# A change to a kernel

A Trainium2 kernel in raw Bass. Each change is traced through the code before it is run; then its result is given, and at the end why.

## The inputs

From the reference program:

~~~python
kernel_name = 'mk_metaformer_d2_conv_nhwc128_3f5a04'
~~~

The reference program's inputs, by name, type and shape:

~~~text
x: float32 [32, 56, 56, 128]
L0_conv_rpb_table: float32 [169, 4]
L0_conv_w_qkv: float32 [384, 128]
L0_conv_w_proj: float32 [128, 128]
L0_conv_b_proj: float32 [128]
L0_ffn_router_w: float32 [128, 8]
L0_ffn_router_b: float32 [8]
L0_ffn_expert_w: float32 [8, 128, 128]
L0_ffn_expert_b: float32 [8, 128]
L1_conv_Wf: float32 [128, 260]
L1_conv_bf: float32 [260]
L1_conv_k0: float32 [3, 3, 1, 128]
L1_conv_k1: float32 [5, 5, 1, 128]
L1_conv_k2: float32 [7, 7, 1, 128]
L1_conv_Wh: float32 [128, 128]
L1_conv_bh: float32 [128]
L1_conv_gamma: float32 [128]
L1_conv_beta: float32 [128]
L1_conv_Wp: float32 [128, 128]
L1_conv_bp: float32 [128]
L1_ffn_W: float32 [128, 128]
L1_ffn_V: float32 [128, 128]
L1_ffn_gamma: float32 [128]
L1_ffn_beta: float32 [128]
~~~

## The kernel

This version passes the check below. Parts that the changes do not touch are left out, as marked.

~~~python
from contextlib import ExitStack
import concourse.bass as bass
from concourse import mybir
F32 = mybir.dt.float32
ALU = mybir.AluOpType
ACT = mybir.ActivationFunctionType
AX = mybir.AxisListType
P = 128
C = 128
IMG = 56
PIX = IMG * IMG
WS = 7
# ... lines 13 to 28 left out
    def val(self, scale=1, plus=0):
        return self.loop * (self.unroll * scale) + (self.off * scale + plus)
    def slot(self, n):
        assert self.unroll % n == 0
        return self.off % n
# ... lines 34 to 48 left out
def hold(eng, sem, value, ticks):
    eng.wait_ge(sem, value)
    eng.sem_inc(ticks, 1)
# ... lines 52 to 54 left out
    def sb(self, name, shape):
        return self.ctx.enter_context(self.nc.sbuf_tensor(f"{self.name}_{name}", shape, F32))
    def ps(self, name, shape):
        return self.ctx.enter_context(self.nc.psum_tensor(f"{self.name}_{name}", shape, F32))
    def sem(self, name):
        self.used.append(self.ctx.enter_context(self.nc.semaphore(f"{self.name}_{name}")))
        return self.used[-1]
    def sems(self, name, n):
        return [self.sem(f"{name}{i}") for i in range(n)]
    def clear(self):
        with self.nc.Block() as block:
            @block.gpsimd
            def _(pool):
                for sem in self.used:
                    pool.sem_clear(sem)
    def block(self):
        self.ctx.callback(self.clear)
        return self.ctx.enter_context(self.nc.Block())
def dram(ap, offset, dims):
    return bass.AP(ap.tensor, offset, [list(d) for d in dims])
def row_to_all(ap, n, offset=0):
    return dram(ap, offset, [(0, P), (1, n)])
def attention_stage(nc, B, x_win, w_qkv_t, w_proj_t, b_proj, rpb_rev, shift_mask, ident, x1):
    N = B * 8
    PAIRS, W = 4, 8
    SCALE = float(HD) ** -0.5
    EPS = 1e-6
    U = 8
    S = Stage(nc, "att")
    with S.ctx:
        idn = S.sb("idn", [P, P])
        wqkv = S.sb("wqkv", [C, 3 * C])
        wproj = S.sb("wproj", [C, C])
        bproj = S.sb("bproj", [P, C])
        halfneg = S.sb("halfneg", [P, PAIRS])
        mask = S.sb("mask", [P, 2, PAIRS * WTOK])
        bias = S.sb("bias", [P, 2, HEADS, PAIRS * WTOK])
        relb = S.sb("relb", [P, HEADS, WTOK])
        xin = S.sb("xin", [P, 8, PAIRS, C])
# ... lines 94 to 99 stand in the diff
        kT = S.sb("kT", [C, W * WTOK])
        vv = S.sb("vv", [P, 2, W, 2 * HD])
        sc = S.sb("sc", [P, PAIRS * HEADS, 64])
        pr = S.sb("pr", [P, PAIRS * HEADS, 64])
        mx = S.sb("mx", [P, PAIRS * HEADS])
        sm = S.sb("sm", [P, PAIRS * HEADS])
        rs = S.sb("rs", [P, PAIRS * HEADS])
        prT = S.sb("prT", [P, 2, PAIRS, P])
        oT = S.sb("oT", [C, W, 64])
        x1s = S.sb("x1s", [P, 2, PAIRS, C])
        rel_dram = nc.dram_tensor("rel_dram", (HEADS, WTOK, WTOK), F32).ap()
        psc = S.ps("psc", [P, HEADS, BANK])
        pf = S.ps("pf", [P, 2, BANK])
        pb = S.ps("pb", [P, 2, BANK])
        const_in = S.sem("const_in")
        ticks = S.sem("ticks")
        rel_in, rel_spread = S.sem("rel_in"), S.sem("rel_spread")
        zeroed_v = S.sem("zeroed_v")
        zeroed_p = S.sem("zeroed_p")
        rel_zero = S.sem("rel_zero")
        bias_built = S.sem("bias_built")
        x_in = S.sems("x_in", 8)
        stats_part = S.sem("stats_part")
# ... lines 123 to 129 stand in the diff
        xT_out, q_out, k_out, v_out = (S.sem(f"{n}_out") for n in ("xT", "q", "k", "v"))
        scored = S.sem("scored")
        biased = S.sem("biased")
        maxed = S.sem("maxed")
        shifted = S.sem("shifted")
        exped = S.sem("exped")
        summed = S.sem("summed")
        inverted = S.sem("inverted")
        probs = S.sem("probs")
        turned = S.sems("turned", 2)
        prT_out = S.sems("prT_out", 2)
        attended = S.sem("attended")
        oT_out = S.sem("oT_out")
        projected = S.sem("projected")
        x1_ready = S.sem("x1_ready")
        x1_out = S.sems("x1_out", 2)
        block = S.block()
        @block.sync
        def _(sp):
            for dst, src in ((idn[:], ident), (wqkv[:], w_qkv_t), (wproj[:], w_proj_t),
                             (bproj[:], row_to_all(b_proj, C)), (mask[:], shift_mask)):
                sp.dma_start(dst, src).then_inc(const_in, 16)
            SIDE = 2 * WS - 1
            for h in range(HEADS):
                for r1 in range(WS):
                    off = h * SIDE * SIDE + (WS - 1 - r1) * SIDE + WS - 1
                    sp.dma_start(dram(rel_dram, (h * WTOK + r1 * WS) * WTOK, [(WS, WS), (WTOK, WS), (1, WS)]),
                                 dram(rpb_rev, off, [(SIDE, WS), (-1, WS), (1, WS)])).then_inc(rel_spread, 16)
            sp.wait_ge(rel_spread, 16 * HEADS * WS)
            sp.wait_ge(rel_zero, 1)
            for base in (0, 64):
                sp.dma_start(relb[base:base + WTOK, :, :],
                             dram(rel_dram, 0, [(WTOK, WTOK), (WTOK * WTOK, HEADS), (1, WTOK)])).then_inc(rel_in, 16)
            def load(n):
                s = n.slot(8)
                for odd in range(2):
                    src = dram(x_win, n.val(W * WTOK * C, odd * WTOK * C),
                               [(C, WTOK), (2 * WTOK * C, PAIRS), (1, C)])
                    sp.dma_start(xin[odd * 64:odd * 64 + WTOK, s, :, :], src).then_inc(x_in[s], 16)
            def step(n, first, last):
                if first == 0:
                    for k in range(6):
                        load(n + k)
                if last < -6:
                    if first >= 2:
                        hold(sp, x1_ready, n.val(1, -1), ticks)
                    load(n + 6)
                hold(sp, x1_ready, n.val(1, 1), ticks)
                for pair in range(PAIRS):
                    for odd in range(2):
                        off = n.val(WS * IMG * C, (2 * pair + odd) * WS * C)
                        sp.dma_start(dram(x1, off, [(IMG * C, WS), (C, WS), (1, C)]),
                                     x1s[odd * 64:odd * 64 + WTOK, n.slot(2), pair, :]).then_inc(x1_out[n.slot(2)], 16)
            sp.wait_ge(zeroed_p, 8)
            run_steps(sp, N, U, step, 6)
            for s in range(2):
                sp.wait_ge(x1_out[s], 16 * W * ((N + 1 - s) // 2))
        @block.gpsimd
        def _(pool):
            for s in range(8):
                pool.memset(xin[:, s, :, :], 0.0).then_inc(zeroed_p, 1)
            pool.memset(halfneg[:], -0.5).then_inc(zeroed_p, 1)
            pool.memset(oT[:], 0.0).then_inc(zeroed_p, 1)
            pool.memset(pr[:], 0.0).then_inc(zeroed_p, 1)
            pool.wait_ge(zeroed_p, 11)
            pool.wait_ge(const_in, 80)
            def norm(n):
# ... lines 197 to 209 stand in the diff
                                   bproj[:].unsqueeze(1).to_broadcast([P, PAIRS, C]), ALU.add).then_inc(bproj_added, 1)
            def step(n, first, last):
                if first == 0:
                    norm(n)
                    norm(n + 1)
                if last < -2:
                    if first >= 2:
                        pool.wait_ge(xT_out, n.val(1, -1))
                        pool.sem_inc(ticks, 1)
                    norm(n + 2)
            run_steps(pool, N, U, step)
        @block.scalar
        def _(act):
            def copy(out, in_):
                return act.activation(out, in_, ACT.Copy)
            def tokens(n):
                act.wait_ge(f0_full, n.val(2, 1))
                copy(xnT[:].rearrange("c (w t) -> c w t", t=WTOK),
                     pf[:, 0, :].rearrange("c (w t) -> c w t", t=64)[:, :, 0:WTOK]).then_inc(xT_out, 1)
            def qk(n):
                act.wait_ge(f1_full, n.val(2, 1))
                act.activation(qT[:], pf[:, 1, 0:W * WTOK], ACT.Copy, scale=SCALE).then_inc(q_out, 1)
                act.wait_ge(f0_full, n.val(2, 2))
                copy(kT[:], pf[:, 0, 0:W * WTOK]).then_inc(k_out, 1)
            def values(n):
                act.wait_ge(f1_full, n.val(2, 2))
                copy(vv[:, n.slot(2), :, :].rearrange("t w c -> t (w c)"), pf[:, 1, :]).then_inc(v_out, 1)
            def probs_by_key(n):
                for half in range(2):
                    act.wait_ge(turned[half], n.val(1, 1))
                    copy(prT[:, half, :, :].rearrange("t q i -> t (q i)"), pb[:, half, :]).then_inc(prT_out[half], 1)
            def exp(n):
                act.wait_ge(shifted, n.val(1, 1))
                act.activation(pr[:, :, 0:WTOK], sc[:, :, 0:WTOK], ACT.Exp).then_inc(exped, 1)
# ... lines 244 to 268 left out
        def _(dve):
# ... lines 270 to 275 left out
            for kind in range(2):
                for h in range(HEADS):
                    dve.tensor_tensor(bias[:, kind, h, :].rearrange("p (q j) -> p q j", j=WTOK),
                                      mask[:, kind, :].rearrange("p (q j) -> p q j", j=WTOK),
                                      relb[:, h, :].unsqueeze(1).to_broadcast([P, PAIRS, WTOK]),
                                      ALU.add).then_inc(bias_built, 1)
            def layer_stats(n):
                a, s = n.slot(4), n.slot(8)
                dve.wait_ge(x_in[s], n.turn(8, 32, 32))
                for t in range(PAIRS):
                    dve.bn_stats(stat[:, a, t, :], xin[:, s, t, :]).then_inc(stats_part, 1)
                hold(dve, stats_part, n.val(PAIRS, PAIRS), ticks)
                for t in range(PAIRS):
                    ins = dve.bn_aggr(mv[:, a, t, :], stat[:, a, t, :])
                ins.then_inc(stats, 1)
            def softmax_front(n, kind):
                dve.wait_ge(scored, n.val(1, 1))
                dve.tensor_tensor(sc[:].rearrange("p (q h) j -> p h q j", h=HEADS)[:, :, :, 0:WTOK],
                                  psc[:, :, 0:PAIRS * WTOK].rearrange("p h (q j) -> p h q j", j=WTOK),
                                  bias[:, kind, :, :].rearrange("p h (q j) -> p h q j", j=WTOK), ALU.add).then_inc(biased, 1)
# ... lines 296 to 298 left out
                dve.tensor_tensor(sc[:, :, 0:WTOK], sc[:, :, 0:WTOK],
                                  mx[:].unsqueeze(2).to_broadcast([P, HEADS * PAIRS, WTOK]),
                                  ALU.subtract).then_inc(shifted, 1)
            def softmax_back(n):
                dve.wait_ge(exped, n.val(1, 1))
                dve.tensor_reduce(sm[:], pr[:, :, 0:WTOK], AX.X, ALU.add).then_inc(summed, 1)
# ... lines 305 to 307 left out
                dve.tensor_tensor(pr[:, :, 0:WTOK], pr[:, :, 0:WTOK],
                                  rs[:].unsqueeze(2).to_broadcast([P, HEADS * PAIRS, WTOK]),
                                  ALU.mult).then_inc(probs, 1)
            def residual(n, first):
# ... lines 312 to 315 left out
                dve.tensor_tensor(x1s[:, n.slot(2), :, :].rearrange("p q c -> p (q c)"), pb[:, 1, :],
                                  xin[:, n.slot(8), :, :].rearrange("p q c -> p (q c)"), ALU.add).then_inc(x1_ready, 1)
            dve.wait_ge(bias_built, 2 * HEADS)
            def step(n, first, last):
# ... lines 320 to 324 left out
                if last < -3:
                    if first >= 1:
                        dve.wait_ge(normed, n.val())
                        dve.sem_inc(ticks, 1)
# ... lines 329 to 336 left out
        def _(pe):
# ... lines 338 to 340 left out
            def turn(n, first):
                pe.wait_ge(normed, n.val(1, 1))
                if first >= 1:
                    pe.wait_ge(k_out, n.val())
                for t in range(PAIRS):
                    ins = pe.transpose(pf[:, 0, t * P:(t + 1) * P], xn[:, n.slot(4), t, :], idn[:])
# ... lines 347 to 361 left out
            def scores(n, first):
# ... lines 363 to 365 left out
                for pair in range(PAIRS):
# ... lines 367 to 373 left out
            def turn_probs(n, first):
# ... lines 375 to 377 left out
                for half in range(2):
                    if half == 1 and first >= 1:
                        hold(pe, x1_ready, n.val(), ticks)
                    for pair in range(PAIRS):
# ... lines 382 to 397 left out
            def project(n):
                pe.wait_ge(oT_out, n.val(1, 1))
                for pair in range(PAIRS):
# ... lines 401 to 427 left out
def expert_stage(nc, B, x1, router_w, router_b, expert_w, expert_b, erank, ident, x2):
    T = 7
# ... lines 430 to 436 left out
    TP = 5
    U = 6
    S = Stage(nc, "moe")
    with S.ctx:
# ... lines 441 to 447 left out
        xin = S.sb("xin", [P, 3, T, C])
        stat = S.sb("stat", [P, 2, T, 6])
        mv = S.sb("mv", [P, 2, T, 2])
        rstd = S.sb("rstd", [P, 2, T])
        nmean = S.sb("nmean", [P, 2, T])
        xn = S.sb("xn", [P, 2, T, C])
# ... lines 454 to 476 left out
        ticks = S.sem("ticks")
# ... lines 478 to 481 left out
        eps_added, rstd_done, normed = S.sem("eps_added"), S.sem("rstd_done"), S.sem("normed")
        nmean_done, normed_act = S.sem("nmean_done"), S.sem("normed_act")
# ... lines 484 to 496 left out
        @block.sync
        def _(sp):
            for dst, src in ((idn[:], ident), (wr[:], router_w), (br[:], row_to_all(router_b, E)),
                             (we[:], dram(expert_w, 0, [(C, C), (C * C, E), (1, C)])),
                             (be[:], expert_b), (rank[:], erank)):
                sp.dma_start(dst, src).then_inc(const_in, 16)
            def load(n):
                sp.dma_start(xin[:, n.slot(3), :, :], dram(x1, n.val(GROUP * C), [(T * C, P), (1, T * C)]))\
                  .then_inc(x_in[n.slot(3)], 16)
            def step(n, first, last):
                if first == 0:
                    for k in range(min(3, N)):
                        load(n + k)
                if last < -3:
                    hold(sp, acc_begun[1], n.val(1, 1), ticks)
                    load(n + 3)
                hold(sp, mixed, n.val(T, T), ticks)
                sp.dma_start(dram(x2, n.val(GROUP * C), [(T * C, P), (1, T * C)]), acc[:, n.slot(3), :, :])\
                  .then_inc(x2_out[n.slot(3)], 16)
            run_steps(sp, N, U, step, 4)
            for s in range(3):
                sp.wait_ge(x2_out[s], 16 * ((N + 2 - s) // 3))
        @block.gpsimd
        def _(pool):
            pool.memset(halfneg[:], -0.5).then_inc(filled, 1)
            pool.wait_ge(filled, 1)
            def scale(n, first):
                a = n.slot(2)
                if first >= 2:
                    hold(pool, normed_act, n.val(1, -1), ticks)
                hold(pool, stats, n.val(1, 1), ticks)
                pool.tensor_scalar(rstd[:, a, :], mv[:, a, :, 1], EPS, None, ALU.add).then_inc(eps_added, 1)
                pool.wait_ge(eps_added, n.val(1, 1))
                pool.tensor_tensor(rstd[:, a, :], rstd[:, a, :], halfneg[:], ALU.pow).then_inc(rstd_done, 1)
# ... lines 531 to 539 stand in the diff
                pool.tensor_tensor(paired[:, b, :, :], scaled[:, b, 0:2, :], scaled[:, b, 2:4, :], ALU.add)\
                    .then_inc(paired_ready, 1)
            def join(n, t, first):
                b = (n.off * T + t) % 2
                if first >= 1 or t >= 2:
                    hold(pool, mixed, n.val(T, t - 1), ticks)
                pool.wait_ge(paired_ready, n.val(T, t + 1))
                pool.tensor_tensor(others[:, b, :], paired[:, b, 0, :], paired[:, b, 1, :], ALU.add)\
                    .then_inc(others_ready, 1)
            def step(n, first, last):
                if first == 0:
                    for k in range(2):
                        scale(n + k, k)
                        for t in range(TP):
                            norm(n + k, t)
                for t in range(T):
                    pair(n, t, first)
                    if 1 <= t <= TP and last < -2:
                        norm(n + 2, t - 1)
                    join(n, t, first)
                    if t == 0 and last < -2:
                        scale(n + 2, first + 2)
                        hold(pool, turned[1], n.val(1, 1), ticks)
            run_steps(pool, N, U, step, 4)
        @block.scalar
        def _(act):
            def front(n, first):
                if first >= 1:
                    act.wait_ge(mixed, n.val(T, -T))
                for b, (t0, t1) in enumerate(HALVES):
                    act.wait_ge(turned[b], n.val(1, 1))
                    act.activation(xnT[:, n.slot(2), t0:t1, :], px[:, b, 0:(t1 - t0) * P], ACT.Copy).then_inc(xT_out[b], 1)
            def norm(n):
                a = n.slot(2)
                hold(act, nmean_done, n.val(1, 1), ticks)
                for t in range(TP, T):
                    ins = act.activation(xn[:, a, t, :], xin[:, n.slot(3), t, :], ACT.Identity,
                                         bias=nmean[:, a, t:t + 1], scale=rstd[:, a, t:t + 1])
# ... lines 578 to 585 left out
            def pick(n, t, first):
                b = (n.off * T + t) % 2
                if first >= 1 or t >= 2:
                    act.wait_ge(paired_ready, n.val(T, t - 1))
                    act.sem_inc(ticks, 1)
                act.wait_ge(expert_done, n.val(T, t + 1))
                for e in range(4):
                    g = gate[:, n.slot(2), t, 4 + e:5 + e]
                    ins = act.activation(scaled[:, b, e, :], pe_out[:, b, 1, e * C:(e + 1) * C], ACT.Identity, scale=g)
                ins.then_inc(scaled_ready, 1)
            def step(n, first, last):
                if first == 0:
                    norm(n)
                    norm(n + 1)
                    front(n, 0)
                    second_weight(n)
                    gates(n)
                for t in range(T):
                    pick(n, t, first)
                    if last < -1:
                        if t == 0:
                            front(n + 1, first)
                        if t == 3:
                            second_weight(n + 1)
                        if t == 5:
                            gates(n + 1)
                    if t == 4 and last < -2:
                        norm(n + 2)
            run_steps(act, N, U, step, 4)
        @block.vector
        def _(dve):
            dve.wait_ge(const_in, CONSTS)
            def layer_stats(n, t0, t1):
                a, s = n.slot(2), n.slot(3)
                if t0 == 0:
                    hold(dve, x_in[s], n.turn(3, 16, 16), ticks)
                for t in range(t0, t1):
                    dve.bn_stats(stat[:, a, t, :], xin[:, s, t, :]).then_inc(stats_part, 1)
# ... lines 624 to 630 stand in the diff
                hold(dve, stats_part, n.val(T, T), ticks)
                for t in range(T):
                    ins = dve.bn_aggr(mv[:, a, t, :], stat[:, a, t, :])
                ins.then_inc(stats, 1)
            ranks = rank[:].unsqueeze(1).to_broadcast([P, T, E])
            def wide(x):
                return x.unsqueeze(2).to_broadcast([P, T, E])
            def route(n, k):
                if k == 0:
                    dve.wait_ge(logits_made, n.val(1, 1))
                    ins = dve.tensor_tensor(logit[:], pr[:, 0:T * E].rearrange("p (t e) -> p t e", e=E),
                                            br[:].unsqueeze(1).to_broadcast([P, T, E]), ALU.add)
                    ins.then_inc(routing, 1)
                    return
                if k == 13:
                    hold(dve, second_ready, n.val(1, 1), ticks)
                dve.wait_ge(routing, n.val(ROUTE_OPS, k))
                i = 0 if k <= 6 else 1
                x, at = (logit, rest)[i], (1, 7)[i]
                if k == at:
                    ins = dve.tensor_reduce(best[:, i, :], x[:], AX.X, ALU.max)
                elif k == at + 1:
                    ins = dve.tensor_tensor(hit[:, i, :, :], x[:], wide(best[:, i, :]), ALU.is_equal)
                elif k == at + 2:
                    ins = dve.tensor_tensor(ranked[:, i, :, :], hit[:, i, :, :], ranks, ALU.mult)
                elif k == at + 3:
                    ins = dve.tensor_reduce(top[:, i, :], ranked[:, i, :, :], AX.X, ALU.max)
                elif k == at + 4:
                    ins = dve.tensor_tensor(one[:, i, :, :], ranked[:, i, :, :], wide(top[:, i, :]), ALU.is_equal)
                elif k == 6:
                    ins = dve.scalar_tensor_tensor(out=rest[:], in0=one[:, 0, :, :], scalar=NOT_CHOSEN,
                                                   in1=logit[:], op0=ALU.mult, op1=ALU.add)
                elif k == 12:
                    ins = dve.tensor_tensor(gap[:], best[:, 1, :], best[:, 0, :], ALU.subtract)
                elif k == 13:
                    ins = dve.tensor_scalar(total[:], second[:], 1.0, None, ALU.add)
                elif k == 14:
                    ins = dve.reciprocal(share[:, 0, :], total[:])
                elif k == 15:
                    ins = dve.tensor_tensor(share[:, 1, :], share[:, 0, :], second[:], ALU.mult)
                elif k in (16, 17):
                    ins = dve.tensor_tensor(part[:, k - 16, :, :], one[:, k - 16, :, :], wide(share[:, k - 16, :]), ALU.mult)
                else:
                    ins = dve.tensor_tensor(gate[:, n.slot(2), :, :], part[:, 0, :, :], part[:, 1, :, :], ALU.add)
# ... lines 675 to 679 left out
            def begin(n, first):
                if first >= 2:
                    dve.wait_ge(x2_out[n.slot(3)], n.turn(3, 16))
                for b, (t0, t1) in enumerate(HALVES):
                    dve.wait_ge(bias_made[b], n.val(1, 1))
                    dve.tensor_tensor(acc[:, n.slot(3), t0:t1, :],
                                      px[:, b, 0:(t1 - t0) * C].rearrange("p (t c) -> p t c", c=C),
                                      xin[:, n.slot(3), t0:t1, :], ALU.add).then_inc(acc_begun[b], 1)
            MIX = 4
            def gated(n, t, e, into, start=False):
                g = gate[:, n.slot(2), t, e:e + 1]
                src = pe_out[:, (n.off * T + t) % 2, 0, e * C:(e + 1) * C]
                if start:
                    dve.tensor_scalar(into, src, g, None, ALU.mult).then_inc(mixing, 1)
                else:
                    dve.scalar_tensor_tensor(out=into, in0=src, scalar=g, in1=into, op0=ALU.mult, op1=ALU.add)\
# ... lines 696 to 709 left out
                route_between(n, t, 2, more)
                hold(dve, mixing, n.val(T * MIX, MIX * t + 1), ticks)
                gated(n, t, 3, odd[:, b, :])
                route_between(n, t, 3, more)
                if first >= 1 or t >= 1:
                    add_others(n, t - 1)
                route_between(n, t, 4, more)
                hold(dve, mixing, n.val(T * MIX, MIX * t + 2), ticks)
                gated(n, t, 2, acc[:, n.slot(3), t, :])
                route_between(n, t, 5, more)
            def tile_of(n, t):
                m, u = (n, t) if t >= 0 else (n - 1, T - 1)
                return acc[:, m.slot(3), u, :], (n.off * T + t) % 2
            def add_odd(n, t):
                a, b = tile_of(n, t)
                hold(dve, mixing, n.val(T * MIX, MIX * (t + 1)), ticks)
                dve.tensor_tensor(a, a, odd[:, b, :], ALU.add).then_inc(joined, 1)
            def add_others(n, t):
                a, b = tile_of(n, t)
                hold(dve, joined, n.val(T, t + 1), ticks)
                dve.wait_ge(others_ready, n.val(T, t + 1))
                dve.tensor_tensor(a, a, others[:, b, :], ALU.add).then_inc(mixed, 1)
            def step(n, first, last):
                if first == 0:
                    for k in range(3):
                        if k >= 1:
                            negate(n + k - 1)
                        if k == 2:
                            hold(dve, normed, n.val(TP, TP), ticks)
                        layer_stats(n + k, 0, T)
                        layer_stats_end(n + k)
                    for k in range(ROUTE_OPS):
                        route(n, k)
                    begin(n, 0)
                more = last < -1
                for t in range(T):
                    mix(n, t, first, more)
                    if last < -2 and t == 2:
                        negate(n + 2)
                    if last < -3 and t == 5:
                        hold(dve, normed, n.val(TP, 2 * TP), ticks)
                        layer_stats(n + 3, 0, 4)
                    if last < -3 and t == 6:
                        layer_stats(n + 3, 4, T)
                if more:
                    begin(n + 1, first + 1)
                else:
                    add_odd(n, T - 1)
                    add_others(n, T - 1)
                if last < -3:
                    layer_stats_end(n + 3)
            run_steps(dve, N, U, step, 4)
        @block.tensor
        def _(pe):
            pe.wait_ge(const_in, CONSTS)
            def turn(n, first):
                hold(pe, normed_act, n.val(1, 1), ticks)
                pe.wait_ge(normed, n.val(TP, TP))
                for b, (t0, t1) in enumerate(HALVES):
                    if first >= 1:
                        pe.wait_ge(acc_begun[b], n.val())
                    for t in range(t0, t1):
                        ins = pe.transpose(px[:, b, (t - t0) * P:(t - t0 + 1) * P], xn[:, n.slot(2), t, :], idn[:])
                    ins.then_inc(turned[b], 1)
            def logits(n, first):
                pe.wait_ge(xT_out[1], n.val(1, 1))
                if first >= 1:
                    pe.wait_ge(routing, n.val(ROUTE_OPS))
                for t in range(T):
                    ins = pe.matmul(pr[:, t * E:(t + 1) * E], xnT[:, n.slot(2), t, :], wr[:], start=True, stop=True)
                ins.then_inc(logits_made, 1)
            def turn_gates(n):
                pe.wait_ge(routing, n.val(ROUTE_OPS, ROUTE_OPS))
                for b, (t0, t1) in enumerate(HALVES):
                    for t in range(t0, t1):
# ... lines 785 to 823 left out
ODD = IMG // 2 + 1
EVEN = IMG // 2
# ... lines 826 to 842 left out
def focal_input_stage(nc, B, x2, Wf, bf, edge_mask, ident, q, c0, gates):
    EPS = 1e-6
    OUT = 2 * C + 4
    CH = 4
# ... lines 847 to 852 left out
    S = Stage(nc, "foc")
    with S.ctx:
# ... lines 855 to 860 left out
        xin = S.sb("xin", [P, 2, ODD, C])
        stat = S.sb("stat", [P, CH, 6])
        mv = S.sb("mv", [P, 4, CH, 2])
        rstd = S.sb("rstd", [P, 4, CH])
        nmean = S.sb("nmean", [P, 4, CH])
        xn = S.sb("xn", [P, 2, 4, C])
# ... lines 867 to 871 left out
        py = S.ps("py", [P, 2, 2, BANK])
        ticks = S.sem("ticks")
# ... lines 874 to 878 left out
        stats_part, stats, eps_added, rstd_done = (S.sem(f"{k}") for k in ("stats_part", "stats", "eps_added", "rstd_done"))
        nmean_done = S.sem("nmean_done")
        normed, turned, xT_out = S.sem("normed"), S.sem("turned"), S.sem("xT_out")
# ... lines 882 to 893 left out
        def _(sp):
# ... lines 895 to 897 left out
            def step(n, first, last):
                m, c = image(n)
                s = m.slot(2)
                if first == 0:
                    for k in range(2):
                        load_rolled(sp, xin[:, k, :, :], ROW, x2, m + k, ODD_ROWS, x_in[k])
                if c < NCH - 1:
                    return
                if last < -NCH - 1:
                    hold(sp, normed, n.val(1, 1), ticks)
                    load_rolled(sp, xin[:, s, :, :], ROW, x2, m + 2, ODD_ROWS, x_in[s])
# ... lines 909 to 927 left out
        def _(pool):
            for s in range(2):
                pool.memset(xin[:, s, :, :], 0.0).then_inc(zeroed, 1)
# ... lines 931 to 933 left out
            def scale(n, first):
                a, tn = n.slot(4), CHUNKS[n.off % NCH][1]
                if first >= 4:
                    hold(pool, normed, n.val(1, -3), ticks)
                hold(pool, stats, n.val(1, 1), ticks)
                pool.tensor_scalar(rstd[:, a, 0:tn], mv[:, a, 0:tn, 1], EPS, None, ALU.add).then_inc(eps_added, 1)
                pool.wait_ge(eps_added, n.val(1, 1))
                pool.tensor_tensor(rstd[:, a, 0:tn], rstd[:, a, 0:tn], halfneg[:, 0:tn], ALU.pow).then_inc(rstd_done, 1)
            def add_bias(n):
# ... lines 943 to 946 left out
                pool.tensor_tensor(x, x, bias[:, 0:C].unsqueeze(1).to_broadcast([P, tn, C]), ALU.add).then_inc(q_biased, 1)
# ... lines 948 to 956 left out
        def _(act):
            act.wait_ge(const_in, 64)
            def normalise(n, first):
                m, c = image(n)
                t0, tn = CHUNKS[c]
                act.wait_ge(nmean_done, n.val(1, 1))
                if first >= 2:
                    act.sem_inc(ticks, 1)
                    act.wait_ge(turned, n.val(1, -1))
                for t in range(tn):
                    ins = act.activation(xn[:, n.slot(2), t, :], xin[:, m.slot(2), t0 + t, :], ACT.Identity,
                                         bias=nmean[:, n.slot(4), t:t + 1], scale=rstd[:, n.slot(4), t:t + 1])
                ins.then_inc(normed, 1)
            def turned_out(n, first):
                tn = CHUNKS[n.off % NCH][1]
                act.wait_ge(turned, n.val(1, 1))
                if first >= 2:
                    act.sem_inc(ticks, 1)
                    act.wait_ge(made, n.val(2, -2))
                act.activation(xnT[:, n.slot(2), 0:tn * P], px[:, n.slot(2), 0:tn * P], ACT.Copy).then_inc(xT_out, 1)
            def step(n, first, last):
# ... lines 978 to 986 left out
                if c == 0 and first >= 2 * NCH:
                    act.wait_ge(q_out[m.slot(2)], m.turn(2, 32))
                    act.sem_inc(ticks, 1)
# ... lines 990 to 994 left out
        def _(dve):
            dve.wait_ge(const_in, 64)
            for k in range(4):
                dve.tensor_scalar(cbias[:, k, :], bias[:, C:2 * C], edge[:, k:k + 1], None, ALU.mult).then_inc(cbias_built, 1)
            dve.wait_ge(cbias_built, 4)
            def layer_stats(n):
# ... lines 1001 to 1004 left out
                for t in range(tn):
                    ins = dve.bn_stats(stat[:, t, :], xin[:, m.slot(2), t0 + t, :])
                ins.then_inc(stats_part, 1)
                hold(dve, stats_part, n.val(1, 1), ticks)
                for t in range(tn):
                    ins = dve.bn_aggr(mv[:, n.slot(4), t, :], stat[:, t, :])
                ins.then_inc(stats, 1)
            def negate(n):
                a, tn = n.slot(4), CHUNKS[n.off % NCH][1]
                hold(dve, rstd_done, n.val(1, 1), ticks)
                dve.scalar_tensor_tensor(out=nmean[:, a, 0:tn], in0=mv[:, a, 0:tn, 0], scalar=-1.0, in1=rstd[:, a, 0:tn],
                                         op0=ALU.mult, op1=ALU.mult).then_inc(nmean_done, 1)
            def step(n, first, last):
# ... lines 1018 to 1031 left out
                for y, t, tn, up, value in pairs(n):
                    dve.wait_ge(made, value)
                    version = 0 if t == 0 else (3 if tn == 1 else 1)
                    dve.tensor_tensor(cs[:, s, :, t:t + tn, :].rearrange("p g j c -> p j g c"),
                                      py[:, y, 0:tn, C:2 * C].rearrange("p j (g c) -> p j g c", c=QUAD),
                                      cbias[:, version:version + tn, :].rearrange("p j (g c) -> p j g c", c=QUAD),
                                      ALU.add).then_inc(ctx_read, up)
                    dve.tensor_tensor(gs[:, s, :, t:t + tn].rearrange("p l j -> p j l"), py[:, y, 0:tn, 2 * C:OUT],
                                      bias[:, 2 * C:OUT].unsqueeze(1).to_broadcast([P, tn, 4]), ALU.add)\
# ... lines 1041 to 1043 left out
        def _(pe):
            pe.wait_ge(const_in, 64)
            def turn(n, first):
                tn = CHUNKS[n.off % NCH][1]
                hold(pe, normed, n.val(1, 1), ticks)
                if first >= 2:
                    hold(pe, xT_out, n.val(1, -1), ticks)
                for t in range(tn):
                    ins = pe.transpose(px[:, n.slot(2), t * P:(t + 1) * P], xn[:, n.slot(2), t, :], idn[:])
# ... lines 1053 to 1069 left out
def convolution_stage(nc, B, c0, gates, kernels, gap_mask, ctx_all):
# ... lines 1071 to 1077 left out
    S = Stage(nc, "conv")
    with S.ctx:
# ... lines 1080 to 1100 left out
        ticks = S.sem("ticks")
# ... lines 1102 to 1168 left out
        def _(pool):
# ... lines 1170 to 1174 left out
            def step(n, first, last):
                pool.wait_ge(activated[1], n.val(1, 1))
                if first >= 1:
                    pool.sem_inc(ticks, 1)
                    pool.wait_ge(combined, n.val())
                pool.tensor_tensor(g2[:], c2[:, n.slot(2), :, 2:2 + EVEN], gate[:, 1, :, :], ALU.mult).then_inc(gated2, 1)
            run_steps(pool, N, U, step, AHEAD)
        @block.scalar
        def _(act):
# ... lines 1184 to 1190 left out
            def gelu(k, n, first):
# ... lines 1192 to 1194 left out
                if first >= slots:
                    act.sem_inc(ticks, 1)
                    act.wait_ge((gated1, gated2, gated3)[k], n.val(1, 1 - slots))
                    if k < 2:
                        act.sem_inc(ticks, 1)
                        act.wait_ge(convolved[k + 1], n.val(1, 1 - slots))
                    else:
                        act.sem_inc(ticks, 1)
# ... lines 1203 to 1208 left out
            def average(n, first):
                act.wait_ge(averaged, n.val(1, 1))
                if first >= 1:
                    act.sem_inc(ticks, 1)
# ... lines 1213 to 1233 left out
        def _(dve):
            dve.wait_ge(const_in, 32)
            def products(n, first):
                s = n.slot(2)
                dve.wait_ge(activated[2], n.val(1, 1))
                dve.tensor_reduce(pooled[:], c3[:, s, :, :], AX.X, ALU.add).then_inc(pooled_part, 1)
                if first >= 1:
                    dve.wait_ge(combined, n.val())
                dve.tensor_tensor(g3[:], c3[:, s, :, :], gate[:, 2, :, :], ALU.mult).then_inc(gated3, 1)
                dve.wait_ge(gated3, n.val(1, 1))
                dve.sem_inc(ticks, 1)
                dve.wait_ge(gated1, n.val(1, 1))
                dve.tensor_tensor(g3[:], g3[:], g1[:], ALU.add).then_inc(summed, 1)
            def first_gate(n, first):
                dve.wait_ge(activated[0], n.val(1, 1))
                if first >= 1:
                    dve.sem_inc(ticks, 1)
                    dve.wait_ge(summed_glob, n.val())
                dve.tensor_tensor(g1[:], c1[:, n.slot(4), :, 1:1 + EVEN], gate[:, 0, :, :], ALU.mult).then_inc(gated1, 1)
            def combine(n, first):
# ... lines 1254 to 1256 left out
                dve.sem_inc(ticks, 1)
                dve.wait_ge(summed, n.val(1, 1))
                dve.tensor_tensor(g1[:], gate[:, 3, :, :], glob[:].unsqueeze(2).to_broadcast([P, B, EVEN]),
                                  ALU.mult).then_inc(gglob, 1)
                dve.wait_ge(gglob, n.val(1, 1))
                dve.tensor_tensor(g3[:], g3[:], g1[:], ALU.add).then_inc(summed_glob, 1)
                dve.wait_ge(summed_glob, n.val(1, 1))
                if first >= 2 * PER and n.off % PER == 0:
                    dve.sem_inc(ticks, 1)
                    dve.wait_ge(stored[s], g.turn(2, 16))
                dve.sem_inc(ticks, 1)
                dve.wait_ge(gated2, n.val(1, 1))
                dve.tensor_tensor(out[:, s, :, n.off % PER, :], g3[:], g2[:], ALU.add).then_inc(combined, 1)
# ... lines 1270 to 1277 left out
        def _(pe):
# ... lines 1279 to 1306 left out
            def average(n, first):
                if first >= 1:
                    pe.wait_ge(glob_ready, n.val())
                    pe.sem_inc(ticks, 1)
# ... lines 1311 to 1326 left out
def focal_output_stage(nc, B, ctx_all, q, x2, Wh, bh, gamma, beta, Wp, bp, ident, x3, gram):
    TOK = 2 * IMG
    CH = 4
# ... lines 1330 to 1334 left out
    S = Stage(nc, "mod")
    with S.ctx:
# ... lines 1337 to 1349 left out
        xin = S.sb("xin", [TOK, 2, EVEN, C])
# ... lines 1351 to 1356 left out
        mv = S.sb("mv", [TOK, 2, 2, CH, 2])
        rstd = S.sb("rstd", [TOK, 2, 2, CH])
        nmean = S.sb("nmean", [TOK, 2, 2, CH])
# ... lines 1360 to 1365 left out
        ticks = S.sem("ticks")
# ... lines 1367 to 1373 left out
        eps_added, rstd_done, nmean_done = S.sems("eps_added", 2), S.sems("rstd_done", 2), S.sems("nmean_done", 2)
# ... lines 1375 to 1382 left out
        def _(sp):
# ... lines 1384 to 1396 left out
            def load_x(m):
                load_rolled(sp, xin[:, m.slot(2), :, :], IMG, x2, m, EVEN_ROWS, x_in[m.slot(2)])
            def step(n, first, last):
# ... lines 1400 to 1404 left out
                if c == NCH - 1:
# ... lines 1406 to 1410 left out
                    sp.dma_start(dram(x3, m.val(PIX * C), [(C, TOK), (TOK * C, EVEN), (1, C)]),
                                 xin[:, m.slot(2), :, :]).then_inc(x3_out[m.slot(2)], 16)
# ... lines 1413 to 1423 left out
        def _(pool):
# ... lines 1425 to 1429 left out
            def rsqrt(n, which, eps, first):
# ... lines 1431 to 1433 left out
                r = rstd[:, which, n.slot(2), :]
                pool.tensor_scalar(r, mv[:, which, n.slot(2), :, 1], eps, None, ALU.add).then_inc(eps_added[which], 1)
                pool.wait_ge(eps_added[which], n.val(1, 1))
                pool.tensor_tensor(r, r, halfneg[0:TOK, :], ALU.pow).then_inc(rstd_done[which], 1)
            def add_bias(n):
# ... lines 1439 to 1441 left out
                x = xin[:, m.slot(2), CH * c:CH * c + CH, :]
                pool.tensor_tensor(x, x, brow[0:TOK, :].unsqueeze(1).to_broadcast([TOK, CH, C]), ALU.add)\
# ... lines 1444 to 1459 left out
        def _(act):
# ... lines 1461 to 1468 left out
            def norm_y(n, first):
                act.wait_ge(nmean_done[0], n.val(1, 1))
                if first >= 2:
                    act.sem_inc(ticks, 1)
                    act.wait_ge(y_turned, n.val(1, -1))
                b = n.slot(2)
                for t in range(CH):
                    ins = act.activation(yn[:, b, t, :], y[:, b, t, :], ACT.Identity,
                                         bias=nmean[:, 0, b, t:t + 1], scale=rstd[:, 0, b, t:t + 1])
                ins.then_inc(y_normed, 1)
            def norm_z(n, first):
                m, c = image(n)
                act.wait_ge(nmean_done[1], n.val(1, 1))
                if first >= 2:
                    act.sem_inc(ticks, 1)
                    act.wait_ge(gram_added, n.val(1, -1))
                b = n.slot(2)
                for t in range(CH):
                    ins = act.activation(z[:, b, t, 0:C], xin[:, m.slot(2), CH * c + t, :], ACT.Identity,
                                         bias=nmean[:, 1, b, t:t + 1], scale=rstd[:, 1, b, t:t + 1])
# ... lines 1489 to 1510 left out
        def _(dve):
            dve.wait_ge(const_in, CONSTS)
            dve.wait_ge(filled, 3)
            dve.tensor_scalar(bmat[:], bmat[:], bcol[:], None, ALU.mult).then_inc(beta_wide, 1)
            dve.tensor_scalar(wpg[:], wp[:], gcol[:], None, ALU.mult).then_inc(scaled, 1)
            dve.wait_ge(bias_made, 1)
            dve.tensor_tensor(brow[:], pm[:, 0, 0:C], bpr[:], ALU.add).then_inc(bias_built, 1)
# ... lines 1518 to 1521 left out
            def statistics_end(n, which):
                hold(dve, parts[which], n.val(1, 1), ticks)
                for t in range(CH):
                    ins = dve.bn_aggr(mv[:, which, n.slot(2), t, :], stat[:, which, t, :])
                ins.then_inc(stats[which], 1)
            def negate(n, which):
                b = n.slot(2)
                hold(dve, rstd_done[which], n.val(1, 1), ticks)
                dve.scalar_tensor_tensor(out=nmean[:, which, b, :], in0=mv[:, which, b, :, 0], scalar=-1.0,
                                         in1=rstd[:, which, b, :], op0=ALU.mult, op1=ALU.mult)\
                   .then_inc(nmean_done[which], 1)
            def add_bh(n, first):
# ... lines 1534 to 1537 left out
                dve.tensor_tensor(y[:, b, :, :], pm[0:TOK, b, :].rearrange("p (t c) -> p t c", c=C),
                                  bhr[0:TOK, :].unsqueeze(1).to_broadcast([TOK, CH, C]), ALU.add).then_inc(biased, 1)
            def multiply_q(n):
# ... lines 1541 to 1545 left out
                dve.tensor_tensor(y[:, b, :, :], y[:, b, :, :], qin[:, m.slot(2), CH * c:CH * c + CH, :], ALU.mult)\
# ... lines 1547 to 1550 left out
            def x_chunk(n):
                m, c = image(n)
                return xin[:, m.slot(2), CH * c:CH * c + CH, :]
            def residual(n):
# ... lines 1555 to 1557 left out
                dve.tensor_tensor(x, pz[0:TOK, n.slot(2), :].rearrange("p (t c) -> p t c", c=C), x, ALU.add)\
# ... lines 1559 to 1657 left out
def recurrent_stage(nc, B, x3, gram, W, w_t, v_t, gamma, beta, ident, out):
# ... lines 1659 to 1661 left out
    SUB = 4
    TT = TC // SUB
    ROWS = TT * B
# ... lines 1665 to 1667 left out
    S = Stage(nc, "rec")
    with S.ctx:
# ... lines 1670 to 1684 left out
        xin = S.sb("xin", [ROWS, 4, SUB, C])
        stat = S.sb("stat", [ROWS, SUB, 6])
        mv = S.sb("mv", [ROWS, 2, SUB, 2])
        rstd = S.sb("rstd", [ROWS, 2, SUB])
        xn = S.sb("xn", [ROWS, 2, SUB, C])
# ... lines 1690 to 1697 left out
        ticks = S.sem("ticks")
# ... lines 1699 to 1701 left out
        stats_part, stats, eps_added, rstd_done, normed = (S.sem(k) for k in ("stats_part", "stats", "eps_added", "rstd_done", "normed"))
# ... lines 1703 to 1710 left out
        def _(sp):
# ... lines 1712 to 1717 left out
            def load(n):
                for sub in range(SUB):
                    move(x3, n, xin[:, n.slot(4), sub, :], sub, x_in[n.slot(4)])
# ... lines 1721 to 1735 left out
        def _(pool):
# ... lines 1737 to 1740 left out
            pool.memset(xn[:], 1.0).then_inc(filled, 1)
# ... lines 1742 to 1744 left out
            def norm(n):
                a = n.slot(2)
                hold(pool, stats, n.val(1, 1), ticks)
                pool.tensor_scalar(rstd[:, a, :], mv[:, a, :, 1], EPS_T, None, ALU.add).then_inc(eps_added, 1)
                pool.wait_ge(eps_added, n.val(1, 1))
                pool.tensor_tensor(rstd[:, a, :], rstd[:, a, :], halfneg[0:ROWS, :], ALU.pow).then_inc(rstd_done, 1)
                hold(pool, rstd_done, n.val(1, 1), ticks)
                for t in range(SUB):
                    ins = pool.tensor_scalar(xn[:, a, t, 0:C - 1], xin[:, n.slot(4), t, 0:C - 1], mv[:, a, t, 0:1],
                                             rstd[:, a, t:t + 1], ALU.subtract, ALU.mult)
                ins.then_inc(normed, 1)
# ... lines 1756 to 1764 left out
        def _(act):
            def step(n, first, last):
                a = n.slot(2)
                for t in range(TC):
                    cs = slice(t * B, (t + 1) * B)
                    if t == 0 and first >= 2:
                        act.wait_ge(y_turned, n.val(1, -1))
                        act.sem_inc(ticks, 1)
# ... lines 1773 to 1776 left out
        def _(dve):
# ... lines 1778 to 1784 left out
            then(dve.tensor_tensor(prod[:], ps[:, 0:C], wt[:], ALU.mult))
            dve.wait_ge(setup_pe, 3)
            then(dve.tensor_scalar(cols[:, 0:2], ps[:, C:C + 2], 1.0 / COUNT, None, ALU.mult))
            then(dve.tensor_tensor(cols[:, 2:3], cols[:, 0:1], cols[:, 0:1], ALU.mult))
            then(dve.tensor_tensor(cols[:, 3:4], cols[:, 1:2], cols[:, 2:3], ALU.subtract))
            then(dve.tensor_scalar(cols[:, 3:4], cols[:, 3:4], EPS, None, ALU.add))
            dve.wait_ge(setup_pool, 1)
            then(dve.tensor_tensor(cols[:, 5:6], cols[:, 4:5], gcol[:], ALU.mult))
            then(dve.tensor_tensor(cols[:, 6:7], cols[:, 5:6], cols[:, 0:1], ALU.mult))
            then(dve.tensor_tensor(cols[:, 7:8], bcol[:], cols[:, 6:7], ALU.subtract))
            then(dve.tensor_scalar(wsc[:], wnat[:], cols[:, 5:6], None, ALU.mult))
# ... lines 1796 to 1799 left out
            then(dve.tensor_scalar(less[:], idn[:], idn[:, C - 1:C], None, ALU.subtract))
            dve.wait_ge(setup_pe, 5)
            then(dve.tensor_copy(wbn[:], ps[:, 256:384]))
            def layer_stats(n):
                a, s = n.slot(2), n.slot(4)
                dve.wait_ge(x_in[s], n.turn(4, 16 * SUB, 16 * SUB))
                for t in range(SUB):
                    dve.bn_stats(stat[:, t, :], xin[:, s, t, :]).then_inc(stats_part, 1)
                hold(dve, stats_part, n.val(SUB, SUB), ticks)
                for t in range(SUB):
                    ins = dve.bn_aggr(mv[:, a, t, :], stat[:, t, :])
# ... lines 1811 to 1814 left out
            def finish(n, first):
                if first >= 2:
                    dve.wait_ge(stored[n.slot(2)], n.turn(2, 16 * SUB))
                    dve.sem_inc(ticks, 1)
                dve.wait_ge(y_turned, n.val(1, 1))
                dve.tensor_tensor(res[:, n.slot(2), :, :], pout[0:ROWS, :].rearrange("p (s c) -> p s c", c=C),
                                  xin[:, n.slot(4), :, :], ALU.add).then_inc(res_made, 1)
            def step(n, first, last):
# ... lines 1823 to 1829 left out
                if last < -2:
                    hold(dve, normed, n.val(1, 1), ticks)
# ... lines 1832 to 1839 left out
        def _(pe):
# ... lines 1841 to 1851 left out
            def turn_in(n, sub):
                if sub == 0:
                    pe.wait_ge(normed, n.val(1, 1))
                ins = pe.transpose(pin[:, sub * ROWS:(sub + 1) * ROWS], xn[:, n.slot(2), sub, :], idn[0:ROWS, 0:ROWS])
# ... lines 1856 to 1873 left out
            def add(n, cs, before):
# ... lines 1875 to 1878 left out
            def step(n, first, last):
# ... lines 1880 to 1885 left out
                for t in range(TC):
                    cs = slice(t * B, (t + 1) * B)
                    if t == 0 and first == 0:
                        add(n, cs, y0[:])
                    else:
                        before = yT[:, a, (t - 1) * B:t * B] if t else yT[:, 1 - a, (TC - 1) * B:TC * B]
                        pe.wait_ge(moved, n.val(TC, t))
                        add(n, cs, before)
# ... lines 1894 to 1986 left out
~~~

## The check

Each version is built for the chip and then run in the instruction-level simulator with its race detector on. The run must end, and the outputs must be finite and agree with the reference within bounds. A version can fail by a data race, a semaphore race, a deadlock, NaN or inf, wrong values, a read of memory that it has not written, or a refusal by the build. The simulator fills memory that was never written with NaN and refuses most reads of bytes that still belong to an earlier tile.

## Change 1, to the kernel above

~~~diff
--- before.py
+++ after.py
@@ -94,6 +94,7 @@
         stat = S.sb("stat", [P, 4, PAIRS, 6])
         mv = S.sb("mv", [P, 4, PAIRS, 2])
         rstd = S.sb("rstd", [P, 4, PAIRS])
+        nmean = S.sb("nmean", [P, 4, PAIRS])
         xn = S.sb("xn", [P, 4, PAIRS, C])
         xnT = S.sb("xnT", [C, W * WTOK])
         qT = S.sb("qT", [C, W * WTOK])
@@ -123,7 +124,7 @@
         stats = S.sem("stats")
         eps_added = S.sem("eps_added")
         rstd_done = S.sem("rstd_done")
-        centred = S.sem("centred")
+        nmean_done = S.sem("nmean_done")
         normed = S.sem("normed")
         bproj_added = S.sem("bproj_added")
         f0_full, f1_full = S.sem("f0_full"), S.sem("f1_full")
@@ -197,13 +198,15 @@
                 a, s = n.slot(4), n.slot(8)
                 hold(pool, stats, n.val(1, 1), ticks)
                 pool.tensor_scalar(rstd[:, a, :], mv[:, a, :, 1], EPS, None, ALU.add).then_inc(eps_added, 1)
+                pool.tensor_scalar(nmean[:, a, :], mv[:, a, :, 0], -1.0, None, ALU.mult)
                 pool.wait_ge(eps_added, n.val(1, 1))
                 pool.tensor_tensor(rstd[:, a, :], rstd[:, a, :], halfneg[:], ALU.pow).then_inc(rstd_done, 1)
-                pool.wait_ge(rstd_done, n.val(1, 1))
-                pool.sem_inc(ticks, 1)
+                hold(pool, rstd_done, n.val(1, 1), ticks)
+                pool.tensor_tensor(nmean[:, a, :], nmean[:, a, :], rstd[:, a, :], ALU.mult).then_inc(nmean_done, 1)
+                hold(pool, nmean_done, n.val(1, 1), ticks)
                 for t in range(PAIRS):
-                    ins = pool.tensor_scalar(xn[:, a, t, :], xin[:, s, t, :], mv[:, a, t, 0:1],
-                                             rstd[:, a, t:t + 1], ALU.subtract, ALU.mult)
+                    ins = pool.tensor_scalar(xn[:, a, t, :], xin[:, s, t, :], rstd[:, a, t:t + 1],
+                                             nmean[:, a, t:t + 1], ALU.mult, ALU.add)
                 ins.then_inc(normed, 1)
                 pool.wait_ge(normed, n.val(1, 1))
                 pool.tensor_tensor(xin[:, s, :, :], xin[:, s, :, :],
@@ -531,9 +534,9 @@
             def norm(n, t):
                 a = n.slot(2)
                 if t == 0:
-                    hold(pool, rstd_done, n.val(1, 1), ticks)
-                pool.tensor_scalar(xn[:, a, t, :], xin[:, n.slot(3), t, :], mv[:, a, t, 0:1],
-                                   rstd[:, a, t:t + 1], ALU.subtract, ALU.mult).then_inc(normed, 1)
+                    hold(pool, nmean_done, n.val(1, 1), ticks)
+                pool.tensor_scalar(xn[:, a, t, :], xin[:, n.slot(3), t, :], rstd[:, a, t:t + 1],
+                                   nmean[:, a, t:t + 1], ALU.mult, ALU.add).then_inc(normed, 1)
             def pair(n, t, first):
                 b = (n.off * T + t) % 2
                 hold(pool, scaled_ready, n.val(T, t + 1), ticks)
@@ -624,7 +627,7 @@
             def negate(n):
                 a = n.slot(2)
                 hold(dve, rstd_done, n.val(1, 1), ticks)
-                dve.scalar_tensor_tensor(out=nmean[:, a, TP:T], in0=mv[:, a, TP:T, 0], scalar=-1.0, in1=rstd[:, a, TP:T],
+                dve.scalar_tensor_tensor(out=nmean[:, a, :], in0=mv[:, a, :, 0], scalar=-1.0, in1=rstd[:, a, :],
                                          op0=ALU.mult, op1=ALU.mult).then_inc(nmean_done, 1)
             def layer_stats_end(n):
                 a = n.slot(2)
~~~

### Trace

1. The hunks, in order.
   - Attention buffers: adds `nmean` `[P, 4, PAIRS]` in SBUF, 64 bytes a partition.
   - Attention semaphores: `centred` becomes `nmean_done`; the number of semaphores is unchanged.
   - Attention `norm(n)` on gpsimd: adds a `tensor_scalar` into `nmean`, a `tensor_tensor` multiply by `rstd`, and a hold on `nmean_done`; the normalisation becomes `xin * rstd + nmean`.
   - Expert `norm(n, t)` on gpsimd: the hold moves from `rstd_done` to `nmean_done`; the operands become `rstd` and `nmean` in place of `mv` and `rstd`.
   - Expert `negate(n)` on vector: writes `nmean[:, a, :]`, columns 0 to 6, instead of columns `TP:T`, 5 to 6.

2. Attention, legality. All new operands are fp32 in SBUF, so GpSimd's lack of a PSUM port does not matter. The pointer scalars `rstd[:, a, t:t + 1]` and `nmean[:, a, t:t + 1]` share one dtype. `mv[:, a, :, 0]` is a stride-2 read of the same form as `mv[:, a, :, 1]` on the line above it. Growth is 64 bytes. Is `centred` still used in an omitted line? The printed `norm` had no use of it, and the omitted lines cannot be checked here.

3. Attention, first write of `nmean`. The line `pool.tensor_scalar(nmean[:, a, :], mv[:, a, :, 0], -1.0, None, ALU.mult)` carries no increment. Is its reader ordered behind it? For n=0, a=0, the order on gpsimd is: add eps (`eps_added` 1), write `nmean`, wait `eps_added >= 1`, pow (`rstd_done` 1), `hold(pool, rstd_done, 1)`, multiply into `nmean`. The pow follows the unsignalled write on the same queue, and its completion is what the multiply awaits. The Trainium skill states that ScalarE, VectorE and GpSimdE queues are strict FIFO, and that Q7 core k starts instruction N+1 only when it has finished its own share of N. Each core reads here only its own 16 partitions, in which it wrote `nmean` before it did the pow. The pow completes only when every core has finished its share, so the unsignalled write has finished as well. Closed by `hold(pool, rstd_done, n.val(1, 1), ticks)`.

4. Attention, remaining orders. The multiply raises `nmean_done` to n+1, and `hold(pool, nmean_done, n.val(1, 1), ticks)` precedes the reads. Slot reuse: n=4 rewrites slot 0, and the readers of n=0 are on the same engine and followed by `pool.wait_ge(normed, n.val(1, 1))` in that trip. `mv` is now read before `normed` rises, so the vector engine's `dve.wait_ge(normed, n.val())` still covers those reads. Arithmetic: `x*rstd - mean*rstd` equals `(x - mean)*rstd` up to rounding. Zeroed padding rows have variance 0, `rstd` about 1000 and `nmean` a signed zero, so they stay finite. Nothing fails in this stage.

5. Expert `negate`, first in isolation. Slot a of `nmean` is `[P, 7]`, and the in-place operands `mv[:, a, :, 0]` and `rstd[:, a, :]` are both 7 wide. It waits `rstd_done >= n+1`, which the pow in `scale(n)` supplies for all 7 columns. The reads in pool's `norm` for t=0 to 4 therefore have a writer under that name. The new dependency is pool `norm(n)` after vector `negate(n)` after pool `scale(n)`.

6. Expert prologue. Does the new dependency stall here?
   - Vector: `layer_stats(0)` and its end; then at k=1 `negate(0)` awaits `rstd_done >= 1`.
   - Pool: `scale(0)` gives `rstd_done` 1; `norm(0, 0)` holds until `nmean_done >= 1`, which `negate(0)` gives.
   - Vector: `layer_stats(1)` and its end; at k=2 `negate(1)` awaits `rstd_done >= 2`.
   - Pool finishes `norm(0, 0..4)` (`normed` 5), does `scale(1)` (`rstd_done` 2), then holds for `nmean_done >= 2`, which `negate(1)` gives.
   - Vector: `hold(dve, normed, n.val(TP, TP), ticks)` needs 5, already met.

   The prologue drains, leaving `nmean_done` at 2.

7. Expert main step n=0 on pool. For t=0: `pair(0,0)`, `join(0,0)` (`others_ready` 1), `scale(2, 2)`, then the hold on `turned[1]`. For t=1 the body is `pair(n, t, first)`, then `norm(n + 2, t - 1)` under `if 1 <= t <= TP and last < -2`, then `join(n, t, first)`. So `norm(2, 0)` comes before `join(0, 1)`. It now executes `hold(pool, nmean_done, n.val(1, 1), ticks)` with n=2, which needs `nmean_done >= 3`. Before the change it needed `rstd_done >= 3`, which pool's own `scale(2)` had supplied.

8. Who raises `nmean_done` to 3? `negate(2)` on vector, called by `if last < -2 and t == 2: negate(n + 2)`, after `mix(n, t, first, more)` of the same trip. Vector must therefore complete the issue of `mix(0, 2)` first. Does `mix(0, 2)` need anything that pool has not yet done? Its body contains `if first >= 1 or t >= 1: add_others(n, t - 1)`, hence `add_others(0, 1)`. That runs `dve.wait_ge(others_ready, n.val(T, t + 1))`, which is `others_ready >= 2`.

9. `others_ready` is incremented only at the end of `join`: `join(0,0)` makes it 1, `join(0,1)` makes it 2. But `join(0,1)` stands behind `norm(2,0)` on the pool queue. The cycle is:
   - pool: `norm(2,0)` waits for `nmean_done >= 3`, and `join(0,1)` is behind it;
   - vector: `add_others(0,1)` inside `mix(0,2)` waits for `others_ready >= 2`, and `negate(2)` is behind it.

   Could an engine pass its wait? Each engine has its own instruction stream, and a later instruction on that stream does not overtake the wait. Another source of `nmean_done`? The printed vector step has only the prologue calls for groups 0 and 1 and this call for n+2. The omitted lines lie within `mix` and its route helper, but the two waits that close the cycle and the call site of `negate` are printed.

10. Is the guard `last < -2` true at n=0? The vector prologue makes statistics for three groups, and this guard marks that group n+2 exists, as the guard for the load of n+3 is `last < -3`. Both sides of the cycle carry the same guard. A middle trip repeats it: pool at t=1 needs `nmean_done >= n+3`, while vector at t=2 needs `others_ready >= 7n+2` and pool stands at 7n+1. Near the end the guard turns false and no new `norm` is issued, but the first step never gets past t=1.

11. Other places. Scalar's `norm(n + 2)` comes at t == 4, after vector's t == 2, so its hold on `nmean_done` was compatible with the old placement. Reuse of an `nmean` slot is guarded less directly now: `negate(2)` rewrites slot 0 columns 0 to 4, which pool's `norm(0)` read. `negate(2)` awaits `rstd_done >= 3` from `scale(2)`, queued after those reads on pool, so this order holds. No earlier race appears in the expert stage.

12. Weighing. The attention rewrite closes, and so does the widened `negate`. The moved hold in the expert `norm` makes pool wait at t=1 for a vector instruction that stands behind a wait on pool's `join` of t=1. The cycle depends on no timing and is met in the first main step of the expert stage. The forecast is a hang there, with pool and vector waiting on each other.

Verdict before the run: it deadlocks (chance of passing: 3 in 100).

### Result

The version deadlocked.

~~~text
DeadlockException: Deadlock detected!
simulate(): machine quiescent with 8 timeline(s) still parked — deadlock:
  Core 0: DVE waits for PL, PL waits for DVE.
  The program has branches, so an instruction said to be still to come may never run.
  Core 0: DVE is stuck at I-8813 (TensorTensor, kernel.py:734): moe_others_ready (Sem181) is 1 and must be >= 2. PL I-5636 (TensorTensor, kernel.py:550) would add 1, but comes 2 instructions after I-5633, where PL is stuck; 152 more instructions would add to it.
  Core 0: PL is stuck at I-5633 (EventSemaphore, just before kernel.py:538): moe_nmean_done (Sem158) is 2 and must be >= 3. DVE I-8823 (TensorScalarPtr, kernel.py:630) would add 1, but comes 6 instructions after I-8813, where DVE is stuck; 19 more instructions would add to it.
  Core 0: PE is stuck at I-13643 (EventSemaphore, just before kernel.py:803): moe_mixing (Sem176) is 11 and must be >= 12. DVE I-8818 (TensorScalarPtr, kernel.py:698) would add 1, but comes 3 instructions after I-8813, where DVE is stuck; 604 more instructions would add to it.
  Core 0: SP is stuck at I-5394 (EventSemaphore, just before kernel.py:517): moe_mixed (Sem178) is 1 and must be >= 7. DVE I-8813 (TensorTensor, kernel.py:734) would add 1, but DVE is stuck at it; 152 more instructions would add to it.
  Core 0: ACT is stuck at I-7171 (Activation, kernel.py:584): moe_routing (Sem165) is 25 and must be >= 32. DVE I-8815 (TensorScalarPtr, kernel.py:664) would add 1, but comes 1 instruction after I-88
~~~

## Trying a fix

Step 9 found this cycle: DVE at I-8813 has moe_others_ready 1, needs 2; PL at I-5633 has moe_nmean_done 2, needs 3. `negate(n + 2)` must precede DVE's wait for `join(n, 1)`; after `mix(n, 1)`, `scale(n + 2)` alone feeds it.

~~~diff
--- before.py
+++ after.py
@@ -748,5 +748,5 @@
                 for t in range(T):
                     mix(n, t, first, more)
-                    if last < -2 and t == 2:
+                    if last < -2 and t == 1:
                         negate(n + 2)
                     if last < -3 and t == 5:
~~~

After `mix(n, 1)`, which needs only `join(n, 0)`, `negate(n + 2)` awaits `rstd_done` n+3 from `scale(n + 2)`, ahead of pool's blocked `norm`. Its slot is free: DVE has awaited `normed` for group n, and `scale` awaited `normed_act`. No count or space changes. The remaining risks are left-out waits inside `mix` and a race or rounding difference that the deadlock hid; both look small. Chance of passing: 88 in 100.

The patched version passed the check.

The passing run confirms that the first main step, the later groups and the widened `negate` finish with agreeing values; it was not run on a chip. The patch cures the cycle and keeps the whole change. Vector now meets its wait for `scale(n + 2)` one trip earlier. The forecast's "which needs only `join(n, 0)`" is true only of Pool's joins: `mix` also holds `mixing` and `joined`. No other printed place needs the mend.

## Why change 1 failed

The rule comes from the code: an increment queued behind a wait cannot satisfy anything on which that wait depends.

Before the change Pool's `norm` waited for `rstd_done`, which Pool's own `scale(n + 2)` had raised a trip earlier, so vector could place `negate` after `t == 2`; only scalar's `norm` at `t == 4` read its result.

The Trainium skill lists an unsatisfiable set of semaphore waits among the causes of hangs, so a chip would hang too.

The trace in hindsight. Steps 7 to 9 decided it, and they hold.

Step 4 is false in "Zeroed padding rows have variance 0": the add of `bproj` covers all partitions of `xin[:, s, :, :]`, and loads refill only 49 rows of each 64. That variance holds for a slot's first use; from n=8, where such a group exists, the padding holds added `bproj`. The verdict is untouched.

Step 5 is wrong to call `mv[:, a, :, 0]` and `rstd[:, a, :]` in-place operands: `negate` reads them and writes `nmean`. Their widths are as it says.

Step 2 left open whether left-out lines use `centred`; the failing run reached the expert stage, so the build accepted the names. Step 9 leaned on left-out lines of `mix`; the message shows no earlier supplier of `nmean_done`, and the patched version passes with `negate` moved one trip.

To carry over. When a wait is moved from a semaphore its own engine raises to one another engine raises, find where that engine issues the increment, in the same loop trip or another, and check that no wait ahead of it needs, directly or through further waits, an instruction queued behind the moved wait.
